# A change to a kernel

A Trainium2 kernel in raw Bass. Each change is traced through the code before it is run; then its result is given, and at the end why.

## The inputs

The reference program's inputs, by name, type and shape:

~~~text
x: float32 [16, 256, 128]
ctx_1024: float32 [16, 1601, 128]
g_xattn: float32 [1]
g_ffn: float32 [1]
L0_xattn_Wq: float32 [16, 128, 8]
L0_xattn_Wk: float32 [16, 128, 8]
L0_xattn_Wv: float32 [16, 128, 8]
L0_xattn_Wo: float32 [128, 128]
L0_ffn_router_w: float32 [8, 128]
L0_ffn_w1: float32 [8, 512, 128]
L0_ffn_b1: float32 [8, 512]
L0_ffn_w2: float32 [8, 128, 512]
L0_ffn_b2: float32 [8, 128]
~~~

## The kernel

This version passes the check below. Parts that the changes do not touch are left out, as marked.

~~~python
import math
from contextlib import ExitStack
import concourse.bass as bass
import numpy as np
from concourse import mybir
F32 = mybir.dt.float32
F32R = mybir.dt.float32r
I32 = mybir.dt.int32
ALU = mybir.AluOpType
ACT = mybir.ActivationFunctionType
AX = mybir.AxisListType
B, N, D = 16, 256, 128
M = 1601
H, DH = 16, 8
NE, HID = 8, 512
P = 128
SCALE = 0.125
LN_EPS = 1e-5
TOPK_EPS = 1e-8
NT = N // P
TILES = B * NT
HG = 4
NG = H // HG
KT = -(-M // P)
UNITS = NG * KT
# ... lines 26 to 31 left out
VW = VC * (H - 1) + 32
PARTS = 3
MAXROW = PARTS * HG * DH
SCORE_ROWS = MAXROW + 2
# ... lines 36 to 39 left out
PT_BUFS = 8
BLK = 512
NBLK = B * N // BLK
BT = BLK // P
# ... lines 44 to 49 stand in the diff
GUESS = float(0x5F3759DF)
NEWTON = 3
# ... lines 52 to 58 stand in the diff
def schedule():
    ev = []
    n_max = HG * NT * NW
    n_groups = B * NG
    def at_batch(e, b):
        return e + (b,) if e[0] == "N" else e[:1] + (b,) + e[1:]
# ... lines 65 to 84 left out
    for u in range(B * UNITS):
# ... lines 86 to 92 left out
        if u % 2 and u >= LAG:
            ev += [("PV", v) for v in (u - LAG, u - LAG + 1) if v % 2 or not last(v)]
        elif u % 2 == 0 and u >= LAG and last(u - LAG + 1):
            ev.append(("PV", u - LAG + 1))
        if u % 2:
            ev += parts.pop(0)
        if u % KT == TURN_AT and G + 1 < n_groups:
            ev.append(("MT", G + 1))
        if b + 1 < B and r in NEXT_AT:
            ev.append(at_batch(NEXT_AT[r], b + 1))
        if b > 0 and r in LAST_AT:
# ... lines 104 to 121 stand in the diff
        def sb(name, shape, dt=F32):
            return ctx.enter_context(nc.sbuf_tensor(name, shape, dt))
        def sem(name):
            return ctx.enter_context(nc.semaphore(name))
        def carve(flat, sizes):
            at, parts = 0, []
            for n in sizes:
                parts.append(flat[:, at:at + n])
                at += n
            return parts
        x_sb = sb("x_sb", [P, TILES, D])
        xn2T = sb("xn2T", [P, B * N])
        kpack = sb("kpack", [P, 2, NG, M], F32R)
        khl = sb("khl", [P, 2, M], F32R)
        qmask = sb("qmask", [P, 2, NG, HG, N], F32R)
        qhl = sb("qhl", [P, 2, N], F32R)
        arena = sb("arena", [P, 2 * M + 2 * KT * VW + PT_BUFS * BLK])
        ctx_f, vaug_f, pt_f = carve(arena, [2 * M, 2 * KT * VW, PT_BUFS * BLK])
# ... lines 140 to 152 stand in the diff
        xh, xl, cwT = carve(khl[:, :, :].rearrange("p s m -> p (s m)"), [2 * BLK] * 3)
        xh, xl, cwT = (v.rearrange("p (k n) -> p k n", n=BLK) for v in (xh, xl, cwT))
        wq_sb, wk_sb, wv_sb, wo_sb = (sb(n, [P, D]) for n in ("wq_sb", "wk_sb", "wv_sb", "wo_sb"))
        id_sb = sb("id_sb", [P, P])
        rw_sb = sb("rw_sb", [P, NE])
        wraw = sb("wraw", [P, 2, 2, HID])
        b1_sb = sb("b1_sb", [P, NE * HC])
        b2_sb = sb("b2_sb", [P, NE])
        gate = sb("gate", [P, 2])
        tgate = sb("tgate", [P, 2])
# ... lines 163 to 166 left out
        concT = sb("concT", [P, N])
        rden = sb("rden", [P, NT * H // 2])
        mx = sb("mx", [P, NT * HG, NW])
        nmx = sb("nmx", [P, NT * HG])
        mxhl = sb("mxhl", [P, NT, 2, HG], F32R)
        mxT = sb("mxT", [2 * HG, N], F32R)
        bst = sb("bst", [P, NT, 6])
        stat = sb("stat", [P, NT, 2])
        var = sb("var", [P, NT])
        half = sb("half", [P, NT], I32)
# ... lines 177 to 190 stand in the diff
        s_x = sem("s_x")
        s_ctx = [sem("s_ctx0"), sem("s_ctx1")]
        s_wraw = [sem("s_wraw0"), sem("s_wraw1")]
        s_fill = sem("s_fill")
        s_init = sem("s_init")
        s_seed = sem("s_seed")
        s_pool = sem("s_pool")
# ... lines 198 to 203 stand in the diff
        s_khi = sem("s_khi")
        s_klo = sem("s_klo")
        s_qd = [[sem(f"s_qd{i}{g}") for g in range(NG)] for i in range(2)]
        s_kd = [[sem(f"s_kd{i}{g}") for g in range(NG)] for i in range(2)]
# ... lines 208 to 213 left out
        s_st = sem("s_st")
# ... lines 215 to 222 left out
        s_lgt = sem("s_lgt")
        s_lg = sem("s_lg")
        s_pe = sem("s_pe")
        s_cw = sem("s_cw")
        s_wh = sem("s_wh")
        s_wl = sem("s_wl")
# ... lines 229 to 231 left out
        s_hg = sem("s_hg")
# ... lines 233 to 247 left out
        read_out = []
# ... lines 249 to 252 left out
        def waiter(eng):
            seen = {}
            def wait(s, value):
                if value > seen.get(id(s), 0):
                    seen[id(s)] = value
                    eng.wait_ge(s, value)
            return wait
        @block.sync
        def _(eng):
            wait = waiter(eng)
            xs = x.rearrange("(t p) d -> p t d", p=P)
            eng.dma_start(x_sb[:, 0:NT, :], xs[:, 0:NT, :]).then_inc(s_x0, 16)
            eng.dma_start(wk_sb[:, :], wk).then_inc(s_w, 16)
            eng.dma_start(ctx_sb[:, 0, :], ctxT[0]).then_inc(s_ctx[0], 16)
            for dst, src in ((id_sb, ident), (wq_sb, wq), (wv_sb, wv)):
                eng.dma_start(dst[:, :], src).then_inc(s_w, 16)
            eng.dma_start(x_sb[:, NT:TILES, :], xs[:, NT:TILES, :]).then_inc(s_x, 16)
            for dst, src in ((wo_sb, woT), (rw_sb, rwT), (b1_sb, b1T), (b2_sb, b2T),
                             (gate, gates.partition_broadcast(P)), (ehot_f, ehots)):
                eng.dma_start(dst[:, :], src).then_inc(s_w2, 16)
            eng.dma_start(ctx_sb[:, 1, :], ctxT[1]).then_inc(s_ctx[1], 16)
            def load_expert(ex):
# ... lines 275 to 286 stand in the diff
                        r = part * HG * DH
# ... lines 288 to 293 stand in the diff
                                          qhl[h * DH:(h + 1) * DH, Q_PART[part], :]
                                          .bitcast(F32)).then_inc(s_qd[b % 2][g], 16)
                elif e[0] == "V" and e[2] == len(VCH) - 1:
                    b = e[1]
                    if b + 2 < B:
                        wait(s_v, len(VCH) * (b + 1))
                        eng.dma_start(ctx_sb[:, b % 2, :], ctxT[b + 2]).then_inc(s_ctx[b % 2], 16)
                    if b == 0:
                        load_expert(0)
                        load_expert(1)
                elif e[0] == "MT":
                    b, g = divmod(e[1], NG)
                    wait(s_mxT, e[1] + 1)
                    for half_no in range(2):
                        eng.dma_start(
                            qmask[MAXROW + half_no:MAXROW + half_no + 1, b % 2, g, :, :]
# ... lines 310 to 319 stand in the diff
                eng.dma_start(outs[:, k * BT:(k + 1) * BT, :],
                              x_sb[:, k * BT:(k + 1) * BT, :]).then_inc(s_out, 16)
            eng.wait_ge(s_out, 16 * NBLK)
        @block.gpsimd
        def _(eng):
            wait = waiter(eng)
            own = [0]
            def done(ins):
# ... lines 328 to 340 stand in the diff
                for _ in range(NEWTON):
                    done(eng.tensor_tensor(tmp[:, :], rstd[:, :], rstd[:, :], ALU.mult))
                    done(eng.tensor_tensor(tmp[:, :], tmp[:, :], var[:, :], ALU.mult))
                    done(eng.tensor_scalar(tmp[:, :], tmp[:, :], -0.5, 1.5, ALU.mult, ALU.add))
                    done(eng.tensor_tensor(rstd[:, :], rstd[:, :], tmp[:, :], ALU.mult))
                if i > 0:
                    wait(s_misc, misc_no[norms[i - 1]] + 1)
                for t in range(NT):
                    eng.tensor_scalar(xn[:, t, :], x_sb[:, b * NT + t, :], stat[:, t, 0:1],
                                      rstd[:, t:t + 1], ALU.subtract, ALU.mult).then_inc(s_xn, 1)
            n = 0
            for i in range(NBLK * NE):
                k, ex = divmod(i, NE)
                wait(s_yt, i + 1)
                if ex > 0:
                    wait(s_acc, n)
                    eng.tensor_tensor(acc[:, k % 2, :], acc[:, k % 2, :], yt[:, i % 2, :],
                                      ALU.add).then_inc(s_acc, 1)
                    n += 1
        @block.tensor
        def _(eng):
            wait = waiter(eng)
            def misc_bank(e):
                if misc_no[e]:
# ... lines 365 to 377 stand in the diff
                               kpack[0:SCORE_ROWS, b % 2, g, kt * P:kt * P + n],
                               qmask[0:SCORE_ROWS, b % 2, g, 2 * p:2 * p + 2, :],
                               start=True, stop=True).then_inc(s_st, 1)
                elif kind == "MX":
                    G, m = e[1:]
                    b, g = divmod(G, NG)
                    tj, w = divmod(m, NW)
                    t, j = divmod(tj, HG)
                    if m == 0:
                        wait(s_qd[b % 2][g], 16 * PARTS * HG * (b // 2 + 1))
                        wait(s_kd[b % 2][g], 16 * PARTS * (b // 2 + 1))
                    wait(s_red, n_mx - MX_BUFS + 1)
# ... lines 390 to 394 left out
                elif kind == "MT":
                    misc_bank(e)
                    wait(s_mxhl, e[1] + 1)
                    for t in range(NT):
                        ins = eng.transpose(
                            misc[0:2 * HG, t * P:(t + 1) * P],
                            mxhl[:, t, :, :].rearrange("p s j -> p (s j)").bitcast(F32), id_sb[:, :])
                    ins.then_inc(s_misc, 1)
                elif kind == "PV":
# ... lines 404 to 408 left out
                    wait(s_pvs, b * NG + g)
                    for j in range(HG):
# ... lines 411 to 413 left out
                        ins = eng.matmul(
# ... lines 415 to 418 left out
                    ins.then_inc(s_pv, 1)
                elif kind in ("X", "L"):
                    misc_bank(e)
                    wait(s_xn, NT * (norm_no[e] + 1))
                    for t in range(NT):
                        ins = eng.transpose(misc[:, t * P:(t + 1) * P], xn[:, t, :], id_sb[:, :])
                    ins.then_inc(s_misc, 1)
                elif kind == "Q":
                    misc_bank(e)
                    wait(s_xnT, e[1] + 1)
                    eng.matmul(misc[:, 0:N], wq_sb[:, :], xnT[:, :],
                               start=True, stop=True).then_inc(s_misc, 1)
# ... lines 431 to 440 stand in the diff
                    t0, tn = VCH[c]
                    for i in range(tn):
                        n = key_rows(t0 + i)
                        ins = eng.matmul(misc[0:n, i * D:(i + 1) * D],
                                         ctx_sb[:, b % 2, (t0 + i) * P:(t0 + i) * P + n],
                                         wv_sb[:, :], start=True, stop=True)
                    ins.then_inc(s_misc, 1)
                elif kind == "F1":
                    b, i = e[1:]
                    misc_bank(e)
                    wait(s_pvs, b * NG + 2 * i + 2)
                    for q in range(2 * NT):
                        at = q % NT * 2 + q // NT
                        ins = eng.transpose(misc[:, at * P:(at + 1) * P],
                                            pv_sb[:, i, q * P:(q + 1) * P], id_sb[:, :])
                    ins.then_inc(s_misc, 1)
                elif kind == "F2":
                    misc_bank(e)
                    wait(s_conc, 2 * (e[1] + 1))
                    for t in range(NT):
                        ins = eng.transpose(misc[:, t * P:(t + 1) * P],
                                            conc[:, t, :, :, :].rearrange("p g j e -> p (g j e)"),
                                            id_sb[:, :])
                    ins.then_inc(s_misc, 1)
                elif kind == "R":
# ... lines 466 to 468 left out
                    for t in range(NT):
                        i = b * NT + t
                        ins = eng.matmul(misc[:, t * NE:(t + 1) * NE], xn2T[:, i * P:(i + 1) * P],
                                         rw_sb[:, :], start=True, stop=True)
                    ins.then_inc(s_misc, 1)
                elif kind == "F3":
                    misc_bank(e)
                    wait(s_concT, e[1] + 1)
                    wait(s_w2, 16 * N_W2)
                    for t in range(NT):
# ... lines 479 to 490 stand in the diff
                    ins = eng.transpose(
                        turn[0:2 * NE, t * P:(t + 1) * P],
                        cwhl[:, k * BT + t, :, :].rearrange("p s e -> p (s e)").bitcast(F32),
                        id_sb[:, :])
                ins.then_inc(s_cwp, 1)
            def spread_weights(i):
                k, ex = divmod(i, NE)
# ... lines 498 to 501 left out
            def turn_back(k):
                wait(s_acc, (NE - 1) * (k + 1))
                wait(s_cwT, min(k + 2, NBLK))
                for t in range(BT):
                    ins = eng.transpose(turn[:, t * P:(t + 1) * P],
                                        acc[:, k % 2, t * P:(t + 1) * P], id_sb[:, :])
                ins.then_inc(s_tp, 1)
            for q in range(CHUNKS + HLAG + 2 * HC):
# ... lines 510 to 536 stand in the diff
                i3, c3 = divmod(q - 2 * HC + 1, HC)
                if c3 == 0 and 0 <= i3 < NBLK * NE:
                    if i3 == 0:
                        weight_rows(0)
                    spread_weights(i3)
                if c3 == 2 and i3 >= 0:
                    k3, e3 = divmod(i3, NE)
                    if e3 == 5 and k3 + 1 < NBLK:
# ... lines 545 to 555 stand in the diff
                    c, n = 2 * u + p, key_rows(u % KT)
                    wait(s_st, c + 1)
                    wait(s_pv, (c - PT_BUFS) // 2 + 1)
                    eng.activation(pt[0:n, c % PT_BUFS, :], st[c % ST_BUFS][0:n, :], ACT.Exp,
                                   scale=SCALE).then_inc(s_exp, 1)
                elif kind == "PC":
                    b, g = divmod(e[1], NG)
                    wait(s_pv, KT * (e[1] + 1))
                    if b > 0:
                        wait(s_misc, misc_no["F1", b - 1, g // 2] + 1)
                    cols = slice(g % 2 * N, (g % 2 + 1) * N)
                    eng.activation(pv_sb[:, g // 2, cols], pv[:, cols], ACT.Copy).then_inc(s_pvs, 1)
                elif kind == "X":
                    wait(s_misc, misc_no[e] + 1)
                    eng.activation(xnT[:, :], misc[:, 0:N], ACT.Copy).then_inc(s_xnT, 1)
                elif kind == "L":
                    wait(s_misc, misc_no[e] + 1)
                    eng.activation(xn2T[:, e[1] * N:(e[1] + 1) * N], misc[:, 0:N],
                                   ACT.Copy).then_inc(s_x2T, 1)
                elif kind == "Q":
                    b = e[1]
                    wait(s_misc, misc_no[e] + 1)
                    if b > 0:
                        for g in range(NG):
                            wait(s_qd[(b - 1) % 2][g], 16 * PARTS * HG * ((b - 1) // 2 + 1))
                    eng.activation(qhl[:, 0, :], misc[:, 0:N], ACT.Copy).then_inc(s_qhi, 1)
# ... lines 582 to 592 stand in the diff
                    n = key_rows(t0 + tn - 1)
                    wait(s_misc, misc_no[e] + 1)
                    wait(s_pv, UNITS * (b - 1))
                    if b == 0:
                        wait(s_init, N_INIT)
                    eng.activation(
                        vaug[0:n, b % 2, t0:t0 + tn, 0:VC * H]
                        .rearrange("p t (h c) -> p t h c", c=VC)[:, :, :, 0:DH],
                        misc[0:n, 0:tn * D].rearrange("p (t h e) -> p t h e", t=tn, e=DH),
                        ACT.Copy).then_inc(s_v, 1)
                elif kind == "MT":
                    G = e[1]
                    wait(s_misc, misc_no[e] + 1)
                    if G > 0:
                        wait(s_mxd[(G - 1) % 2], 32 * ((G - 1) // 2 + 1))
                    eng.activation(mxT[:, :], misc[0:2 * HG, 0:N], ACT.Copy).then_inc(s_mxT, 1)
                elif kind == "F2":
                    wait(s_misc, misc_no[e] + 1)
                    eng.activation(concT[:, :], misc[:, 0:N], ACT.Copy).then_inc(s_concT, 1)
# ... lines 612 to 645 stand in the diff
                i3, c3 = divmod(q - 2 * HC + 1, HC)
                if c3 == 0 and 0 <= i3 < NBLK * NE:
                    if i3 == 0:
                        wait(s_cwp, 1)
                        eng.activation(cwT[0:2 * NE, 0, :], turn[0:2 * NE, :],
                                       ACT.Copy).then_inc(s_cwT, 1)
                    wait(s_cbp, i3 + 1)
                    wait(s_yt, i3 - CWB + 1)
                    eng.activation(cwb[:, i3 % CWB, :], spread[:, :], ACT.Copy).then_inc(s_cb, 1)
                if c3 == 2 and i3 >= 0:
                    k3, e3 = divmod(i3, NE)
                    if e3 == 5 and k3 + 1 < NBLK:
                        wait(s_cwp, k3 + 2)
# ... lines 659 to 664 stand in the diff
            own = [0]
            def done(ins):
                ins.then_inc(s_dve, 1)
                own[0] += 1
                eng.wait_ge(s_dve, own[0])
            def added(i):
                return 0 if i < 0 else (i // NE) * (NE - 1) + i % NE
            def add_to_x(eng, wait, k):
                wait(s_tp, k + 1)
# ... lines 674 to 682 stand in the diff
            def own_steps():
                eng.wait_ge(s_dve, own[0])
            chains = []
            def advance():
                if chains and next(chains[0], "over") == "over":
                    chains.pop(0)
            def finish_chains():
                while chains:
                    advance()
            def split_maxima():
# ... lines 693 to 697 left out
                eng.tensor_tensor(mxhl[:, :, 1, :], neg, mxhl[:, :, 0, :].bitcast(F32),
                                  ALU.subtract).then_inc(s_mxhl, 1)
                yield
            def norm_steps(which, b):
# ... lines 702 to 705 left out
                wait(s_xn, NT * norm_no[which, b])
# ... lines 707 to 712 left out
                yield
                own_steps()
                after_own(eng.tensor_scalar(var[:, :], stat[:, :, 1], LN_EPS, None, ALU.add))
                yield
                own_steps()
                after_own(eng.tensor_scalar(half[:, :], var[:, :].bitcast(I32), 1, None,
                                            ALU.logical_shift_right))
                yield
                own_steps()
# ... lines 722 to 731 stand in the diff
                    tj, w = divmod(m, NW)
                    wait(s_mxp, n_mx + 1)
                    if m == 0:
                        own_steps()
                    eng.tensor_reduce(mx[:, tj, w:w + 1], mxp[n_mx % MX_BUFS][:, 0:WIN],
                                      AX.X, ALU.max).then_inc(s_red, 1)
                    n_mx += 1
                    advance()
                elif kind == "MF":
                    G = e[1]
                    finish_chains()
                    wait(s_red, n_mx)
                    if G > 0:
                        wait(s_misc, misc_no[("MT", G - 1)] + 1)
                    after_own(eng.tensor_reduce(nmx[:, :], mx[:, :, :], AX.X, ALU.max,
                                                negate=True))
                    chains.append(split_maxima())
# ... lines 749 to 754 stand in the diff
                                      ALU.subtract).then_inc(s_qlo, 1)
                elif kind == "K":
# ... lines 757 to 763 stand in the diff
                    i = e[2]
                    wait(s_misc, misc_no[e] + 1)
                    fin = misc[:, :].rearrange("p (q c) -> p q c", c=32)
                    done(eng.reciprocal(rden[:, :], fin[:, :, DH]))
                    if i == 0 and e[1] > 0:
                        wait(s_misc, misc_no["F2", e[1] - 1] + 1)
                    eng.tensor_tensor(
                        conc[:, :, 2 * i:2 * i + 2, :, :].rearrange("p t g j e -> p t (g j) e"),
                        fin[:, :, 0:DH].rearrange("p (t h) e -> p t h e", t=NT),
                        rden[:, :].rearrange("p (t h) -> p t h", t=NT).unsqueeze(3)
                        .to_broadcast([P, NT, H // 2, DH]),
                        ALU.mult).then_inc(s_conc, 1)
                elif kind == "F3":
                    b = e[1]
                    wait(s_misc, misc_no[e] + 1)
                    wait(s_tanh, 1)
                    xb = x_sb[:, b * NT:(b + 1) * NT, :].rearrange("p t d -> p (t d)")
                    eng.scalar_tensor_tensor(xb, misc[:, 0:N], tgate[:, 0:1], xb,
                                             ALU.mult, ALU.add).then_inc(s_res, 1)
                elif kind == "R":
                    b = e[1]
                    wait(s_misc, misc_no[e] + 1)
# ... lines 786 to 841 stand in the diff
                if q < CHUNKS:
                    wait(s_hg, q + 1)
                    wait(s_f2, q - RING + 1)
                    if q % 2 == 0:
                        wait(s_hh, q // 2 + 1)
                    else:
                        done(eng.tensor_copy(hh[:, q % RING, :], hf[:, q % RING, :]))
# ... lines 849 to 855 stand in the diff
                i3, c3 = divmod(q - 2 * HC, HC)
                if c3 == 0 and 0 <= i3 < NBLK * NE:
                    k3, e3 = divmod(i3, NE)
                    wait(s_f2, HC * (i3 + 1))
                    wait(s_cb, i3 + 1)
                    if e3 == 0:
                        wait(s_tp, k3 - 1)
                        dst = acc[:, k3 % 2, :]
                    else:
                        wait(s_acc, added(i3 - 2))
                        dst = yt[:, i3 % 2, :]
                    eng.scalar_tensor_tensor(dst, yp[i3 % 2][:, :], b2_sb[:, e3:e3 + 1],
                                             cwb[:, i3 % CWB, :], ALU.add, ALU.mult)\
# ... lines 869 to 874 stand in the diff
_INS = ["x", "ctxT", "gates", "wq", "wk", "wv", "woT", "rwT", "w1T", "b1T", "w2T", "b2T", "ident",
        "ehots"]
def _lay_out(i):
    a = {k: np.asarray(v) for k, v in i.items()}
    heads = lambda w: w.transpose(1, 0, 2).reshape(D, D)
    return {
        "x": a["x"].reshape(B * N, D),
# ... lines 882 to 896 left out
def kernel(**inputs):
# ... lines 898 to 902 left out
    for name in _INS:
        a = np.ascontiguousarray(laid[name])
        arrays[f"in_{name}"] = a
        args.append(nc.dram_tensor(f"in_{name}", a.shape, mybir.dt.from_np(a.dtype),
                                   kind="ExternalInput").ap())
# ... lines 908 to 911 left out
~~~

## The check

Each version is built for the chip and then run in the instruction-level simulator with its race detector on. The run must end, and the outputs must be finite and agree with the reference within bounds. A version can fail by a data race, a semaphore race, a deadlock, NaN or inf, wrong values, a read of memory that it has not written, or a refusal by the build. The simulator fills memory that was never written with NaN and refuses most reads of bytes that still belong to an earlier tile. The race detector takes semaphore waits and drains, with what follows from them, as order. Queue order serves between TensorE's matmuls and transposes, except in the row-tile case below; on another engine it does not order a compute instruction's write after an earlier compute instruction's read, whatever the distance. It also counts as data races, when nothing orders them, two engines on one PSUM bank and 32-partition quadrant, reads included; two matmuls from different row tiles of one tiling mode into one bank and quadrant; and two Pool instructions in which different Q7 cores both read or both write the same 16 partitions, the cores being counted from each operand's start partition. A wait on an engine's compute instruction covers its earlier compute instructions. Most reads of SBUF or PSUM bytes last written under another tensor's name are refused, padding included.

## Change 1, to the kernel above

~~~diff
--- before.py
+++ after.py
@@ -44,6 +44,7 @@
 HC = HID // P
 CHUNKS = NBLK * NE * HC
 RING = 4
+HP_BUFS = 3
 HLAG = 3
 CWB = 3
 K_PART, Q_PART = (0, 1, 0), (0, 0, 1)
@@ -52,7 +53,11 @@
 NEXT_AT = {0: ("N", "X"), 6: ("X",), 10: ("Q",), 14: ("K", 0), 16: ("K", 1), 18: ("K", 2),
            20: ("K", 3), 23: ("PK", 0), 28: ("V", 0), 29: ("PK", 1), 30: ("V", 1), 32: ("V", 2),
            34: ("V", 3), 37: ("PK", 2), 42: ("PK", 3)}
-LAST_AT = {4: ("F1", 1), 8: ("F2",), 12: ("F3",), 14: ("N", "L"), 24: ("L",), 26: ("R",)}
+LAST_AT = {4: ("F1", 1), 8: ("F2",), 12: ("F3",), 14: ("N", "L"), 24: ("L",), 26: ("R",),
+           29: ("E",)}
+MOE_AT = {38: ("W", 0), 40: ("XS", 0), 42: ("W", 1), 45: ("W", 2), 48: ("W", 3)}
+TAIL_AT = {1: ("F1", 1), 2: ("F2",), 4: ("F3",), 5: ("N", "L"), 10: ("L",), 12: ("R",), 14: ("E",)}
+EARLY = sum(e[0] == "W" for e in MOE_AT.values())
 HALF_AT, TURN_AT = 44, 9
 def key_rows(kt):
     return min(P, M - kt * P)
@@ -104,18 +109,20 @@
             ev.append(at_batch(LAST_AT[r], b - 1))
         if r == HALF_AT:
             ev.append(("F1", b, 0))
-    b = B - 1
+        if b == B - 1 and r in MOE_AT:
+            ev.append(MOE_AT[r])
     ev += [("PV", B * UNITS - n) for n in range(LAG - 1, 0, -1)] + [("PC", n_groups - 1)]
-    ev += [at_batch(LAST_AT[r], b) for r in sorted(LAST_AT)]
-    return ev
-MISC = ("X", "Q", "K", "V", "MT", "F1", "F2", "F3", "L", "R")
+    return ev, {q: at_batch(e, B - 1) for q, e in TAIL_AT.items()}
+def uses_shared_bank(e):
+    return e[0] in ("X", "Q", "V", "MT", "F1", "F2", "F3", "L", "R") or e[0] == "K" and e[1] > 0
 def build(nc, x, ctxT, gates, wq, wk, wv, woT, rwT, w1T, b1T, w2T, b2T, ident, ehots, out):
-    events = schedule()
+    events, tail = schedule()
+    all_events = events + [tail[q] for q in sorted(tail)]
     misc_no = {}
-    for e in events:
-        if e[0] in MISC:
+    for e in all_events:
+        if uses_shared_bank(e):
             misc_no[e] = len(misc_no)
-    norms = [e[1:] for e in events if e[0] == "N"]
+    norms = [e[1:] for e in all_events if e[0] == "N"]
     norm_no = {e: i for i, e in enumerate(norms)}
     ctx = ExitStack()
     with ctx:
@@ -140,13 +147,12 @@
         ctx_sb = ctx_f.rearrange("p (k m) -> p k m", k=2)
         vaug = vaug_f.rearrange("p (k t w) -> p k t w", k=2, t=KT)
         pt = pt_f.rearrange("p (k n) -> p k n", k=PT_BUFS)
-        hf, cwb, yt, acc, eq_f, oh_f = carve(
-            arena, [RING * BLK, CWB * BLK, 2 * BLK, 2 * BLK, TILES * NE, TILES * NE])
+        hf, cwb, yt, acc = carve(arena, [RING * BLK, CWB * BLK, 2 * BLK, 2 * BLK])
         hf, cwb, yt, acc = (v.rearrange("p (k n) -> p k n", n=BLK) for v in (hf, cwb, yt, acc))
-        eq, oh1 = (v.rearrange("p (t e) -> p t e", e=NE) for v in (eq_f, oh_f))
-        w1h, w1l, w2h, cwhl_f = carve(kpack[:, :, :, :].rearrange("p a g m -> p (a g m)"),
-                                      [NE * HID] * 3 + [TILES * 2 * NE])
-        cwhl = cwhl_f.rearrange("p (t s e) -> p t s e", s=2, e=NE)
+        halves = kpack[:, :, :, :].rearrange("p a g m -> p a (g m)")
+        def weights(n, ex):
+            at = (ex % EARLY * 3 + n) * HID
+            return halves[:, ex // EARLY, at:at + HID]
         w2l, hh, hl = carve(qmask[:, :, :, :, :].rearrange("p a g j n -> p (a g j n)"),
                             [NE * HID, RING * BLK, RING * BLK])
         hh, hl = (v.rearrange("p (k n) -> p k n", n=BLK) for v in (hh, hl))
@@ -177,14 +183,17 @@
         rstd = sb("rstd", [P, NT])
         tmp = sb("tmp", [P, NT])
         lg = sb("lg", [P, TILES, NE])
-        cw = sb("cw", [P, TILES, NE])
-        top = sb("top", [P, 4, TILES])
+        cw = sb("cw", [P, NT, NE])
+        cwhl = sb("cwhl", [P, TILES, 2, NE], F32R)
+        eq = sb("eq", [P, NT, NE])
+        oh1 = sb("oh1", [P, NT, NE])
+        top = sb("top", [P, 4, NT])
         rank = sb("rank", [P, NE])
         ehot_f = sb("ehot_f", [2 * NE, NE])
         ehot = sb("ehot", [2 * NE, NE, P], F32R)
         bank = [ctx.enter_context(nc.psum_tensor(f"bank{i}", [P, BLK], F32)) for i in range(8)]
         st, mxp, pv, misc = bank[0:ST_BUFS], bank[3:3 + MX_BUFS], bank[6], bank[7]
-        hp, turn, yp, spread = bank[0:RING], bank[4], bank[5:7], misc
+        hp, spread, turn, yp = bank[0:HP_BUFS], bank[3], bank[4], bank[5:7]
         s_w = sem("s_w")
         s_w2 = sem("s_w2")
         s_x0 = sem("s_x0")
@@ -198,6 +207,7 @@
         s_tanh = sem("s_tanh")
         s_xn = sem("s_xn")
         s_misc = sem("s_misc")
+        s_k0 = sem("s_k0")
         s_xnT = sem("s_xnT")
         s_qhi = sem("s_qhi")
         s_qlo = sem("s_qlo")
@@ -275,12 +285,13 @@
                 for i, w in enumerate((w1T, w2T)):
                     eng.dma_start(wraw[:, ex % 2, i, :], w[:, ex * HID:(ex + 1) * HID]
                                   ).then_inc(s_wraw[ex % 2], 16)
+            def load_after(ex):
+                wait(s_wh, ex + 1)
+                wait(s_wl, ex + 1)
+                load_expert(ex + 2)
             for e in events:
                 if e[0] == "PK":
                     b, g = e[1:]
-                    if b == 0:
-                        wait(s_fill, 2)
-                    wait(s_qlo, b + 1)
                     wait(s_klo, len(KCH) * (b + 1))
                     wait(s_st, 2 * UNITS * (b - 1))
                     for part in range(PARTS):
@@ -288,6 +299,10 @@
                         eng.dma_start(kpack[r:r + HG * DH, b % 2, g, :].bitcast(F32),
                                       khl[g * HG * DH:(g + 1) * HG * DH, K_PART[part], :]
                                       .bitcast(F32)).then_inc(s_kd[b % 2][g], 16)
+                    wait(s_fill, 1 + b)
+                    wait(s_qlo, b + 1)
+                    for part in range(PARTS):
+                        r = part * HG * DH
                         for j in range(HG):
                             h, rj = g * HG + j, r + j * DH
                             eng.dma_start(qmask[rj:rj + DH, b % 2, g, j, :].bitcast(F32),
@@ -310,10 +325,10 @@
                             .bitcast(F32),
                             mxT[half_no * HG:(half_no + 1) * HG, :].bitcast(F32)
                         ).then_inc(s_mxd[e[1] % 2], 16)
-            for ex in range(2, NE):
-                wait(s_wh, ex - 1)
-                wait(s_wl, ex - 1)
-                load_expert(ex)
+                elif e[0] == "W":
+                    load_after(e[1])
+            for ex in range(EARLY, NE - 2):
+                load_after(ex)
             outs = out.rearrange("(t p) d -> p t d", p=P)
             for k in range(NBLK):
                 wait(s_o, k + 1)
@@ -328,13 +343,17 @@
                 ins.then_inc(s_pool, 1)
                 own[0] += 1
                 eng.wait_ge(s_pool, own[0])
-            eng.memset(kpack[MAXROW:P, :, :, :].bitcast(F32), 1.0).then_inc(s_fill, 1)
-            wait(s_fill, 1)
-            eng.memset(qmask[:, :, :, :, :].bitcast(F32), 0.0).then_inc(s_fill, 1)
-            wait(s_fill, 2)
-            for e in events:
+            def zero_half(i):
+                eng.memset(qmask[:, i, :, :, :].bitcast(F32), 0.0).then_inc(s_fill, 1)
+                wait(s_fill, i + 1)
+            zero_half(0)
+            for e in all_events:
                 if e[0] != "N":
                     continue
+                if e[1:] == ("X", 1):
+                    zero_half(1)
+                    eng.memset(kpack[MAXROW:P, :, :, :].bitcast(F32), 1.0).then_inc(s_fill, 1)
+                    wait(s_fill, 3)
                 _, which, b = e
                 i = norm_no[which, b]
                 wait(s_seed, i + 1)
@@ -365,13 +384,15 @@
                     wait(*read_out[misc_no[e] - 1])
             n_mx = 0
             wait(s_w, 16 * N_W)
-            for e in events:
+            def attend(e):
+                nonlocal n_mx
                 kind = e[0]
                 if kind == "S":
                     u, p = e[1:]
                     b, r = divmod(u, UNITS)
                     g, kt = divmod(r, KT)
                     G, c, n = b * NG + g, 2 * u + p, key_rows(kt)
+                    wait(s_fill, 3)
                     wait(s_mxd[G % 2], 32 * (G // 2 + 1))
                     wait(s_exp, c - ST_BUFS + 1)
                     eng.matmul(st[c % ST_BUFS][0:n, :],
@@ -431,10 +452,12 @@
                 elif kind == "K":
                     b, c = e[1:]
                     k0, kn = KCH[c]
-                    misc_bank(e)
+                    if b > 0:
+                        misc_bank(e)
                     wait(s_ctx[b % 2], 16 * (b // 2 + 1))
-                    eng.matmul(misc[:, 0:kn], wk_sb[:, :], ctx_sb[:, b % 2, k0:k0 + kn],
-                               start=True, stop=True).then_inc(s_misc, 1)
+                    dst = misc if b > 0 else bank[c]
+                    eng.matmul(dst[:, 0:kn], wk_sb[:, :], ctx_sb[:, b % 2, k0:k0 + kn],
+                               start=True, stop=True).then_inc(s_misc if b > 0 else s_k0, 1)
                 elif kind == "V":
                     b, c = e[1:]
                     misc_bank(e)
@@ -479,12 +502,13 @@
                         ins = eng.matmul(misc[:, t * P:(t + 1) * P], concT[:, t * P:(t + 1) * P],
                                          wo_sb[:, :], start=True, stop=True)
                     ins.then_inc(s_misc, 1)
+            for e in events:
+                attend(e)
             wait(s_exp, 2 * B * UNITS)
             wait(s_red, n_mx)
             wait(s_pvs, B * NG)
-            wait(*read_out[-1])
             def weight_rows(k):
-                wait(s_cw, 1)
+                wait(s_cw, BT // NT * (k + 1))
                 wait(s_o, k - 1)
                 wait(s_cwT, k)
                 for t in range(BT):
@@ -510,27 +534,30 @@
                 i, c = divmod(q, HC)
                 if q < CHUNKS:
                     k, ex = divmod(i, NE)
-                    w = slice((ex * HC + c) * P, (ex * HC + c + 1) * P)
+                    w = slice(c * P, (c + 1) * P)
+                    w1h, w1l = weights(0, ex)[:, w], weights(1, ex)[:, w]
                     if k == 0 and c == 0:
                         wait(s_wh, ex + 1)
                         wait(s_wl, ex + 1)
                     wait(s_xh, k + 1)
                     wait(s_xl, k + 1)
-                    wait(s_hg, q - RING + 1)
+                    wait(s_hg, q - HP_BUFS + 1)
                     pairs = ((w1h, xh), (w1h, xl), (w1l, xh))
                     for n, (lhs, rhs) in enumerate(pairs):
-                        ins = eng.matmul(hp[q % RING][:, :], lhs[:, w], rhs[:, k % 2, :],
+                        ins = eng.matmul(hp[q % HP_BUFS][:, :], lhs, rhs[:, k % 2, :],
                                          start=(n == 0), stop=(n == 2))
                     ins.then_inc(s_hp, 1)
                 f = q - HLAG
                 if 0 <= f < CHUNKS:
                     i2, c2 = divmod(f, HC)
-                    w = slice(((i2 % NE) * HC + c2) * P, ((i2 % NE) * HC + c2 + 1) * P)
+                    ex2 = i2 % NE
+                    w2 = (weights(2, ex2)[:, c2 * P:(c2 + 1) * P],
+                          w2l[:, (ex2 * HC + c2) * P:(ex2 * HC + c2 + 1) * P])
                     wait(s_hl, f + 1)
                     if c2 == 0:
                         wait(s_yt, i2 - 1)
-                    for n, (lhs, rhs) in enumerate(((w2h, hh), (w2h, hl), (w2l, hh))):
-                        ins = eng.matmul(yp[i2 % 2][:, :], lhs[:, w], rhs[:, f % RING, :],
+                    for n, (lhs, rhs) in enumerate(((w2[0], hh), (w2[0], hl), (w2[1], hh))):
+                        ins = eng.matmul(yp[i2 % 2][:, :], lhs, rhs[:, f % RING, :],
                                          start=(c2 == 0 and n == 0),
                                          stop=(c2 == HC - 1 and n == 2))
                     ins.then_inc(s_f2, 1)
@@ -545,11 +572,16 @@
                         weight_rows(k3 + 1)
                     if e3 == 1 and k3 > 0:
                         turn_back(k3 - 1)
+                if q in tail:
+                    attend(tail[q])
             turn_back(NBLK - 1)
         @block.scalar
         def _(eng):
             wait = waiter(eng)
-            for e in events:
+            def packed(b):
+                for g in range(NG):
+                    wait(s_kd[b % 2][g], 16 * PARTS * (b // 2 + 1))
+            def attend(e):
                 kind = e[0]
                 if kind == "S":
                     u, p = e[1:]
@@ -582,11 +614,13 @@
                 elif kind == "K":
                     b, c = e[1:]
                     k0, kn = KCH[c]
-                    wait(s_misc, misc_no[e] + 1)
-                    if b > 0 and c == 0:
-                        for g in range(NG):
-                            wait(s_kd[(b - 1) % 2][g], 16 * PARTS * ((b - 1) // 2 + 1))
-                    eng.activation(khl[:, 0, k0:k0 + kn], misc[:, 0:kn], ACT.Copy).then_inc(s_khi, 1)
+                    if b > 0:
+                        wait(s_misc, misc_no[e] + 1)
+                        packed(b - 1)
+                    else:
+                        wait(s_k0, c + 1)
+                    src = misc if b > 0 else bank[c]
+                    eng.activation(khl[:, 0, k0:k0 + kn], src[:, 0:kn], ACT.Copy).then_inc(s_khi, 1)
                 elif kind == "V":
                     b, c = e[1:]
                     t0, tn = VCH[c]
@@ -612,34 +646,42 @@
                 elif kind == "N" and e[1:] == ("X", 1):
                     wait(s_w2, 16 * N_W2)
                     eng.activation(tgate[:, :], gate[:, :], ACT.Tanh).then_inc(s_tanh, 1)
+                elif kind == "E":
+                    b = e[1]
+                    l_b = lg[:, b * NT:(b + 1) * NT, :]
+                    wait(s_lg, b + 1)
+                    eng.activation(l_b, l_b, ACT.Exp).then_inc(s_pe, 1)
+                elif kind == "W":
+                    wait(s_st, 2 * UNITS * (B - 1))
+                    split_weights(e[1])
+                elif kind == "XS":
+                    packed(B - 1)
+                    split_block(e[1])
             def split_block(k):
                 wait(s_hp, HC * NE * (k - 1))
                 eng.activation(xh[:, k % 2, :], xn2T[:, k * BLK:(k + 1) * BLK],
                                ACT.Copy).then_inc(s_xh, 1)
             def split_weights(ex):
-                w = slice(ex * HID, (ex + 1) * HID)
                 wait(s_wraw[ex % 2], 32 * (ex // 2 + 1))
-                eng.activation(w1h[:, w], wraw[:, ex % 2, 0, :], ACT.Copy)
-                eng.activation(w2h[:, w], wraw[:, ex % 2, 1, :], ACT.Copy).then_inc(s_wh, 1)
+                eng.activation(weights(0, ex), wraw[:, ex % 2, 0, :], ACT.Copy)
+                eng.activation(weights(2, ex), wraw[:, ex % 2, 1, :], ACT.Copy).then_inc(s_wh, 1)
+            for e in events:
+                attend(e)
             wait(s_pv, B * UNITS)
-            split_weights(0)
-            split_block(0)
-            wait(s_lg, 1)
-            eng.activation(lg[:, :, :], lg[:, :, :], ACT.Exp).then_inc(s_pe, 1)
             for q in range(CHUNKS + 2 * HC):
                 i, c = divmod(q, HC)
                 k, ex = divmod(i, NE)
                 if q < CHUNKS:
                     wait(s_hp, q + 1)
                     wait(s_hl, q - RING + 1)
-                    eng.activation(hf[:, q % RING, :], hp[q % RING][:, :], ACT.Gelu_apprx_tanh,
+                    eng.activation(hf[:, q % RING, :], hp[q % HP_BUFS][:, :], ACT.Gelu_apprx_tanh,
                                    bias=b1_sb[:, ex * HC + c:ex * HC + c + 1]).then_inc(s_hg, 1)
                     if q % 2 == 0:
                         wait(s_hg, q + 1)
                         wait(s_f2, q - RING + 1)
                         eng.activation(hh[:, q % RING, :], hf[:, q % RING, :],
                                        ACT.Copy).then_inc(s_hh, 1)
-                    if c == 0 and k == 0 and ex + 1 < NE:
+                    if c == 0 and k == 0 and EARLY <= ex + 1 < NE:
                         split_weights(ex + 1)
                     if c == 1 and ex == NE - 1 and k + 1 < NBLK:
                         split_block(k + 1)
@@ -659,6 +701,8 @@
                         wait(s_cbp, NE * k3)
                         eng.activation(cwT[0:2 * NE, (k3 + 1) % 2, :], turn[0:2 * NE, :],
                                        ACT.Copy).then_inc(s_cwT, 1)
+                if q in tail:
+                    attend(tail[q])
         @block.vector
         def _(eng):
             wait = waiter(eng)
@@ -674,9 +718,6 @@
                 xb = x_sb[:, k * BT:(k + 1) * BT, :].rearrange("p t d -> p (t d)")
                 eng.scalar_tensor_tensor(xb, turn[:, :], tgate[:, 1:2], xb,
                                          ALU.mult, ALU.add).then_inc(s_o, 1)
-            eng.memset(vaug, 1.0).then_inc(s_init, 1)
-            for e in range(NE):
-                eng.memset(rank[:, e:e + 1], float(NE - e)).then_inc(s_init, 1)
             def after_own(ins):
                 ins.then_inc(s_dve, 1)
                 own[0] += 1
@@ -722,10 +763,60 @@
                 eng.tensor_scalar(rstd[:, :].bitcast(I32), half[:, :], -1.0, GUESS,
                                   ALU.mult, ALU.add).then_inc(s_seed, 1)
                 yield
+            def per_tile(ap):
+                return ap.unsqueeze(2).to_broadcast([P, NT, NE])
+            ranks = rank[:, :].unsqueeze(1).to_broadcast([P, NT, NE])
+            p1, p2, den, key = (top[:, n, :] for n in range(4))
+            def logit_steps(b):
+                l_b = lg[:, b * NT:(b + 1) * NT, :]
+                own_steps()
+                after_own(eng.tensor_reduce(p1, l_b, AX.X, ALU.max))
+                yield
+                own_steps()
+                eng.tensor_tensor(l_b, l_b, per_tile(p1), ALU.subtract).then_inc(s_lg, 1)
+                yield
+            def routing_steps(b):
+                l_b = lg[:, b * NT:(b + 1) * NT, :]
+                cwhl_b = cwhl[:, b * NT:(b + 1) * NT, :, :]
+                wait(s_pe, b + 1)
+                def first_of_largest(value, hot):
+                    return (lambda: eng.tensor_reduce(value, l_b, AX.X, ALU.max),
+                            lambda: eng.tensor_tensor(eq[:, :, :], l_b, per_tile(value),
+                                                      ALU.is_equal),
+                            lambda: eng.tensor_tensor(eq[:, :, :], eq[:, :, :], ranks, ALU.mult),
+                            lambda: eng.tensor_reduce(key, eq[:, :, :], AX.X, ALU.max),
+                            lambda: eng.tensor_tensor(hot, eq[:, :, :], per_tile(key),
+                                                      ALU.is_equal))
+                one, two = oh1[:, :, :], cw[:, :, :]
+                steps = (
+                    lambda: eng.tensor_reduce(den, l_b, AX.X, ALU.add),
+                    lambda: eng.reciprocal(den, den),
+                    lambda: eng.tensor_tensor(l_b, l_b, per_tile(den), ALU.mult),
+                    *first_of_largest(p1, one),
+                    lambda: eng.scalar_tensor_tensor(l_b, one, -2.0, l_b, ALU.mult, ALU.add),
+                    *first_of_largest(p2, two),
+                    lambda: eng.tensor_tensor(den, p1, p2, ALU.add),
+                    lambda: eng.tensor_scalar(den, den, TOPK_EPS, None, ALU.add),
+                    lambda: eng.reciprocal(den, den),
+                    lambda: eng.tensor_tensor(p1, p1, den, ALU.mult),
+                    lambda: eng.tensor_tensor(p2, p2, den, ALU.mult),
+                    lambda: eng.tensor_tensor(one, one, per_tile(p1), ALU.mult),
+                    lambda: eng.tensor_tensor(two, two, per_tile(p2), ALU.mult),
+                    lambda: eng.tensor_tensor(two, two, one, ALU.add),
+                    lambda: eng.tensor_copy(cwhl_b[:, :, 0, :], two))
+                for step in steps:
+                    own_steps()
+                    after_own(step())
+                    yield
+                own_steps()
+                eng.tensor_tensor(cwhl_b[:, :, 1, :], two, cwhl_b[:, :, 0, :].bitcast(F32),
+                                  ALU.subtract).then_inc(s_cw, 1)
+                yield
             n_mx = 0
-            for e in events:
+            def attend(e):
+                nonlocal n_mx
                 kind = e[0]
-                if kind in ("MT", "X", "L"):
+                if kind in ("MT", "X", "L", "E"):
                     finish_chains()
                 if kind == "MX":
                     G, m = e[1:]
@@ -749,6 +840,11 @@
                 elif kind == "N":
                     finish_chains()
                     chains.append(norm_steps(*e[1:]))
+                    if e[1:] == ("X", 0):
+                        finish_chains()
+                        eng.memset(vaug, 1.0).then_inc(s_init, 1)
+                        for ex in range(NE):
+                            eng.memset(rank[:, ex:ex + 1], float(NE - ex)).then_inc(s_init, 1)
                 elif kind == "Q":
                     wait(s_qhi, e[1] + 1)
                     eng.tensor_tensor(qhl[:, 1, :], misc[:, 0:N], qhl[:, 0, :].bitcast(F32),
@@ -757,7 +853,8 @@
                     b, c = e[1:]
                     k0, kn = KCH[c]
                     wait(s_khi, len(KCH) * b + c + 1)
-                    eng.tensor_tensor(khl[:, 1, k0:k0 + kn], misc[:, 0:kn],
+                    src = misc if b > 0 else bank[c]
+                    eng.tensor_tensor(khl[:, 1, k0:k0 + kn], src[:, 0:kn],
                                       khl[:, 0, k0:k0 + kn].bitcast(F32),
                                       ALU.subtract).then_inc(s_klo, 1)
                 elif kind == "F1":
@@ -786,56 +883,31 @@
                     eng.tensor_copy(
                         lg[:, b * NT:(b + 1) * NT, :].rearrange("p t e -> p (t e)"),
                         misc[:, 0:NT * NE]).then_inc(s_lgt, 1)
-            finish_chains()
+                    wait(s_init, N_INIT)
+                    wait(s_lgt, b + 1)
+                    chains.append(logit_steps(b))
+                elif kind == "E":
+                    chains.append(routing_steps(e[1]))
+                elif kind == "W":
+                    split_weights(e[1])
+                elif kind == "XS":
+                    split_block(e[1])
             def split_block(k):
                 wait(s_xh, k + 1)
                 eng.tensor_tensor(xl[:, k % 2, :], xn2T[:, k * BLK:(k + 1) * BLK],
                                   xh[:, k % 2, :].bitcast(F32), ALU.subtract).then_inc(s_xl, 1)
             def split_weights(ex):
-                w = slice(ex * HID, (ex + 1) * HID)
                 wait(s_wh, ex + 1)
-                eng.tensor_tensor(w1l[:, w], wraw[:, ex % 2, 0, :], w1h[:, w].bitcast(F32),
-                                  ALU.subtract)
-                eng.tensor_tensor(w2l[:, w], wraw[:, ex % 2, 1, :], w2h[:, w].bitcast(F32),
-                                  ALU.subtract).then_inc(s_wl, 1)
-            split_weights(0)
-            split_block(0)
-            def per_tile(ap):
-                return ap.unsqueeze(2).to_broadcast([P, TILES, NE])
-            ranks = rank[:, :].unsqueeze(1).to_broadcast([P, TILES, NE])
-            p1, p2, den, key = (top[:, n, :] for n in range(4))
-            wait(s_lgt, B)
-            wait(s_init, N_INIT)
-            done(eng.tensor_reduce(p1, lg[:, :, :], AX.X, ALU.max))
-            eng.tensor_tensor(lg[:, :, :], lg[:, :, :], per_tile(p1), ALU.subtract)\
-               .then_inc(s_lg, 1)
+                eng.tensor_tensor(weights(1, ex), wraw[:, ex % 2, 0, :],
+                                  weights(0, ex).bitcast(F32), ALU.subtract)
+                eng.tensor_tensor(w2l[:, ex * HID:(ex + 1) * HID], wraw[:, ex % 2, 1, :],
+                                  weights(2, ex).bitcast(F32), ALU.subtract).then_inc(s_wl, 1)
+            for e in events:
+                attend(e)
+            finish_chains()
             wait(s_w2, 16 * N_W2)
-            eng.tensor_copy(ehot[:, :, :], ehot_f[:, :].unsqueeze(2).to_broadcast([2 * NE, NE, P]))
-            wait(s_pe, 1)
-            done(eng.tensor_reduce(den, lg[:, :, :], AX.X, ALU.add))
-            done(eng.reciprocal(den, den))
-            done(eng.tensor_tensor(lg[:, :, :], lg[:, :, :], per_tile(den), ALU.mult))
-            def first_of_largest(value, hot):
-                done(eng.tensor_reduce(value, lg[:, :, :], AX.X, ALU.max))
-                done(eng.tensor_tensor(eq, lg[:, :, :], per_tile(value), ALU.is_equal))
-                done(eng.tensor_tensor(eq, eq, ranks, ALU.mult))
-                done(eng.tensor_reduce(key, eq, AX.X, ALU.max))
-                done(eng.tensor_tensor(hot, eq, per_tile(key), ALU.is_equal))
-            first_of_largest(p1, oh1)
-            done(eng.scalar_tensor_tensor(lg[:, :, :], oh1, -2.0, lg[:, :, :],
-                                          ALU.mult, ALU.add))
-            first_of_largest(p2, cw[:, :, :])
-            done(eng.tensor_tensor(den, p1, p2, ALU.add))
-            done(eng.tensor_scalar(den, den, TOPK_EPS, None, ALU.add))
-            done(eng.reciprocal(den, den))
-            done(eng.tensor_tensor(p1, p1, den, ALU.mult))
-            done(eng.tensor_tensor(p2, p2, den, ALU.mult))
-            done(eng.tensor_tensor(oh1, oh1, per_tile(p1), ALU.mult))
-            done(eng.tensor_tensor(cw[:, :, :], cw[:, :, :], per_tile(p2), ALU.mult))
-            done(eng.tensor_tensor(cw[:, :, :], cw[:, :, :], oh1, ALU.add))
-            done(eng.tensor_copy(cwhl[:, :, 0, :], cw[:, :, :]))
-            eng.tensor_tensor(cwhl[:, :, 1, :], cw[:, :, :], cwhl[:, :, 0, :].bitcast(F32),
-                              ALU.subtract).then_inc(s_cw, 1)
+            done(eng.tensor_copy(ehot[:, :, :],
+                                 ehot_f[:, :].unsqueeze(2).to_broadcast([2 * NE, NE, P])))
             for q in range(CHUNKS + 3 * HC):
                 i, c = divmod(q, HC)
                 k, ex = divmod(i, NE)
@@ -849,7 +921,7 @@
                     eng.tensor_tensor(hl[:, q % RING, :], hf[:, q % RING, :],
                                       hh[:, q % RING, :].bitcast(F32),
                                       ALU.subtract).then_inc(s_hl, 1)
-                    if c == 0 and k == 0 and ex + 1 < NE:
+                    if c == 0 and k == 0 and EARLY <= ex + 1 < NE:
                         split_weights(ex + 1)
                     if c == 1 and ex == NE - 1 and k + 1 < NBLK:
                         split_block(k + 1)
@@ -869,6 +941,9 @@
                        .then_inc(s_yt, 1)
                 if c3 == 3 and i3 >= 0 and i3 % NE == 1 and 0 < i3 // NE:
                     add_to_x(eng, wait, i3 // NE - 1)
+                if q in tail:
+                    attend(tail[q])
+                advance()
             add_to_x(eng, wait, NBLK - 1)
 N_W, N_W2 = 4, 6
 N_INIT = 1 + NE
~~~

### Trace

1. The diff, hunk by hunk.
 - Constants: `HP_BUFS = 3`, `LAST_AT` gains `("E",)` at 29, and `MOE_AT`, `TAIL_AT` and `EARLY` are new. `EARLY` counts the W entries 0, 1, 2, 3, so it is 4.
 - `schedule` returns events plus a tail keyed by q. K of batch 0 leaves the shared-bank numbering.
 - Expert weights move into the two kpack halves through `weights(n, ex)`; `eq` and `oh1` leave the arena.
 - `cw`, `eq`, `oh1` and `top` become per batch, `cwhl` becomes its own tensor, and `spread` moves to bank 3.
 - Semaphore `s_k0` is new.
 - Sync: `load_after` and W events are added; PK sends kpack first, then waits `s_fill` and `s_qlo`, then sends qmask.
 - Pool: qmask is zeroed half by half, and the kpack ones rows come with N of ("X", 1).
 - TensorE: S waits `s_fill` 3, K of batch 0 writes `bank[c]`, `hp` has three banks, and tail events run inside the q loop.
 - ScalarE and VectorE: E, W and XS events, routing as chains per batch, and the vaug memset after the first norm.

2. Weight slots. `at = (ex % EARLY * 3 + n) * HID` peaks at (3*3+2)*512 = 5632, so the slice ends at 6144. A half holds NG*M = 4*1601 = 6404 columns, and `ex // EARLY` is 0 or 1. The access is in bounds.

3. Do the early weights overwrite kpack half 0 while scores still read it? Experts 0 to 3 use half 0. The last batch, 15, uses half 15 % 2 = 1, and batch 14 is the last user of half 0. ScalarE executes `wait(s_st, 2 * UNITS * (B - 1))` = 1560 before `split_weights`, which is every score of batches 0 to 14. VectorE follows by `wait(s_wh, ex + 1)`. The same wait frees `w2l`, which is 8*512 = 4096 columns, exactly half 0 of qmask (4*4*256). This closes.

4. K of batch 0 in banks 0 to 3. TensorE writes `bank[c]` and increments `s_k0`; ScalarE executes `wait(s_k0, c + 1)` and increments `s_khi`; VectorE waits `s_khi` before it reads the same bank. The two readers are therefore never in one bank together.
 Could the first maxima reach bank 3 while VectorE still reads it? MX at m == 0 waits `s_kd` for 16 * PARTS. Those DMAs follow sync's `wait(s_klo, len(KCH) * (b + 1))`, which counts VectorE's reads. The first scores wait `s_mxd`, which lies later still. This closes.

5. Routing chains. Logits for batch 0 are copied with `s_lgt`, then `wait(s_lgt, b + 1)` and the chain. At E, `finish_chains()` runs the logit steps, so `s_lg` reaches b + 1 before ScalarE's `wait(s_lg, b + 1)` matters. The routing chain waits `s_pe` b + 1, which ScalarE increments without needing any later VectorE step.
 Is `p1` rewritten while the subtraction still reads it? The subtraction increments only `s_lg`, but the rewrite follows `wait(s_pe, b + 1)`, which ScalarE raises after `s_lg`. Between other steps `own_steps()` stands. No cycle or race shows.

6. The Pool fills. `zero_half(0)` takes `s_fill` from 0 to 1. At N of ("X", 1), `zero_half(1)` takes it to 2, and `eng.memset(kpack[MAXROW:P, :, :, :].bitcast(F32), 1.0).then_inc(s_fill, 1)` takes it to 3, followed by `wait(s_fill, 3)`.
 The guard `if e[1:] == ("X", 1)` is true once, since each (which, batch) pair is one N event. The total over the whole run is 3.
 The kpack rows 96 to 127 are disjoint from the DMA rows 0 to 95. S of any batch waits for 3, so the ones rows are written before they are read. N of ("X", 0) needs only `s_seed` 1 from VectorE, so the fills are reached.

7. Who waits on `s_fill`? On sync the PK branch now contains, with no condition around it, `wait(s_fill, 1 + b)`. The removed lines were `if b == 0:` and `wait(s_fill, 2)`, a value the old two memsets reached.
 - PK of b = 0 waits for 1, met by `zero_half(0)`. Half 0 is the target, so the value is right.
 - PK of b = 1 waits for 2, met by `zero_half(1)`. Half 1 is the target, so the value is right.
 - PK of b = 2 waits for 3, met by the kpack memset.
 - PK of b = 3 waits for 4.
 - PK of b = 15 would wait for 16.

8. Does PK with b = 3 exist, and does the helper let the wait through? `NEXT_AT` has `23: ("PK", 0)`, and `ev.append(at_batch(NEXT_AT[r], b + 1))` runs whenever b + 1 < B. In batch 2 at r = 23 this appends ("PK", 3, 0).
 The helper is `if value > seen.get(id(s), 0)`. On sync `seen` holds 3 after PK of b = 2, and 4 > 3, so `eng.wait_ge(s_fill, 4)` is emitted.

9. Can a fourth increment come from anywhere? The printed increments on `s_fill` are the two from `zero_half` and the kpack memset, all on Pool, and the Pool program is printed whole between the page and the diff. The old waits of 1 and 2 inside it fit an old total of 2. No printed line adds a fourth.

10. Consequence. Sync stops at ("PK", 3, 0), after the three kpack DMAs of group 0 and before its qmask DMAs. `s_qd[1][0]` for batch 3 never gets its second round: MX with m == 0 waits 16 * PARTS * HG * (3 // 2 + 1) = 16*3*4*2 = 384, and only 192 from batch 1 arrived. TensorE stops there, and ScalarE and VectorE run dry behind it. Sync also never issues the output DMAs. The Trainium skill's page Debugging Trainium Hangs names an unsatisfiable semaphore wait as a usual cause of a hang, and this is one.

11. Remaining places, briefly. Moving `s_qlo` behind the kpack DMAs is sound, since those read only khl, guarded by `s_klo`. For `hp`, `wait(s_hg, q - HP_BUFS + 1)` matches three banks, and `spread` in bank 3 does not overlap banks 0 to 2. New SBUF is about 2 KiB for `cwhl`, mostly offset by the smaller `cw` and `top`. The total cannot be formed because VC is in lines left out.

12. Weighing. The changes before batch 3 show no race, and weight reuse in batch 15 is guarded by `s_st`. The count of `s_fill` is certain on every schedule: three increments against a wait for 4 on the sync queue during batch 2's events. The forecast is that the run stops there, with instructions waiting for ever.

Verdict before the run: it deadlocks (chance of passing: 3 in 100).

### Result

The version deadlocked.

~~~text
DeadlockException: Deadlock detected!
simulate(): machine quiescent with 19 timeline(s) still parked — deadlock:
  core 0 I-1529: parked on SemWait { wait: SyncWait { sync_type: semaphore, id: 110, ant_name: Some("s_seed"), wait_mode: sem_ge_imm, wait_value: Some(7), wait_reg: None }, receive_overhead_ns: 35 }
  core 0 I-17779: parked on SemWait { wait: SyncWait { sync_type: semaphore, id: 144, ant_name: Some("s_st"), wait_mode: sem_ge_imm, wait_value: Some(278), wait_reg: None }, receive_overhead_ns: 8 }
  core 0 I-24353: parked on SemWait { wait: SyncWait { sync_type: semaphore, id: 138, ant_name: Some("s_mxp"), wait_mode: sem_ge_imm, wait_value: Some(385), wait_reg: None }, receive_overhead_ns: 11 }
[cut]
~~~

## Trying a fix

Steps 7 to 10 found it: `wait(s_fill, 1 + b)` asks 4 at b = 3 of three increments. The cut message fits: `s_st` 278 parks ScalarE at unit 138, r = 34 of batch 2; `s_mxp` 385, likely batch 3's first maximum, parks VectorE. The wait needs at most 2.

~~~diff
--- before.py
+++ after.py
@@ -300,5 +300,5 @@
                                       khl[g * HG * DH:(g + 1) * HG * DH, K_PART[part], :]
                                       .bitcast(F32)).then_inc(s_kd[b % 2][g], 16)
-                    wait(s_fill, 1 + b)
+                    wait(s_fill, min(1 + b, 2))
                     wait(s_qlo, b + 1)
                     for part in range(PARTS):
~~~

Batch 0 waits for the zeroed half 0 and batch 1 for half 1. Later batches reuse zeroed halves and ask for nothing beyond 2, so sync goes on. The third increment follows the counted two on Pool, hence no semaphore race. No space or count changes. The risk is a fault past batch 3 that the stop hid: weight reuse in batch 15, the tail events or the last routing chains. Their printed waits appear to close. Chance of passing: 84 in 100.

The patched version passed the check.

The run confirms that the wait for a fourth increment was the fault, and that none hidden behind it fails in the simulator; the patched version was not run on a chip. The patch cures: batches 0 and 1 still wait for their own half, and later ones ask for nothing new. It gives up no overlap and no part of the change. No other printed place needs mending.

## Why change 1 failed

A wait for at least a count can be met only if the semaphore's increments over the whole run reach its largest value. The count comes from the Pool program, which fills once and not once per batch. Before the change the guard `if b == 0:` and the fixed `wait(s_fill, 2)` kept the demand at what two memsets supply. A chip would be harmed too (not run): the Trainium skill's page Debugging Trainium Hangs lists unsatisfiable semaphore waits as a cause.

The trace in hindsight. The forecast was right. Step 7 decided it by setting the growing wait against the three increments of step 6, and step 8 showed that the helper lets the 4 through; both hold. Step 10's numbers recount: 16 * 3 * 4 is 192 per batch, and 3 // 2 + 1 makes the demand 384. The pass of the patched version shows no fault in the simulator in the remaining changes of steps 2 to 6 and 11, though no run tested any of those hunks alone. Step 11 left the SBUF total open because VC is not printed; the deadlock was met after the build, so space was no obstacle.

To carry over. When a wait's guard for the first iteration is replaced by a value that grows with the loop index, compare its largest value over all iterations with the total that the semaphore's increments ever add up to. A total that falls short means a deadlock; one that suffices must also be reachable without anything that itself needs the wait to be passed.
